# Regrouping the thirteen selected-row tiles of the last feed-forward layer, with the semaphores that count their gathers

A Trainium2 kernel in raw Bass, reviewed for correctness before it was run.

## The reference

~~~python
import numpy as np
import jax
import jax.numpy as jnp
def _softmax(x, axis=-1):
    return jax.nn.softmax(x, axis=axis)
def _gelu(x):
    return jax.nn.gelu(x, approximate=True)
def _silu(x):
    return jax.nn.silu(x)
def _sigmoid(x):
    return jax.nn.sigmoid(x)
def _layernorm(x, axis=-1, eps=1e-05):
    m = jnp.mean(x, axis=axis, keepdims=True)
    v = jnp.var(x, axis=axis, keepdims=True)
    return (x - m) / jnp.sqrt(v + eps)
def _scatter_add(tgt, idx, src, axis=0):
    return tgt.at[idx].add(src)
def _segment_sum(src, seg, n):
    return jax.ops.segment_sum(src, seg, n)
kernel_name = 'mk_gnn_ffn_d2_gnn_r16_f707b8'
def setup_inputs(seed: int=0):
    np.random.seed(seed)
    _w = jnp.asarray
    def _rec_inputs():
        import jax
        import jax.numpy as jnp
        _gk = jax.random.key(seed)
        x = -0.0003713 + 1 * jax.random.normal(jax.random.fold_in(_gk, 1), (3125, 256), jnp.float32)
        src = jax.random.randint(jax.random.fold_in(_gk, 2), (100000,), 0, 3125, jnp.int32)
        dst = jnp.minimum((3125 * jax.random.uniform(jax.random.fold_in(_gk, 3), (100000,)) ** 2.0).astype(jnp.int32), 49999)
        _o = jnp.argsort(dst, stable=True)
        src = src[_o]
        dst = dst[_o]
        edge_attr_64 = 0.000189758 + 1.00013 * jax.random.normal(jax.random.fold_in(_gk, 11), (100000, 64), jnp.float32)
        return (x, src, dst, edge_attr_64)
    x, src, dst, edge_attr_64 = _rec_inputs()
    def _L0_gnn_setup():
        import jax, jax.numpy as jnp
        import numpy as np
        N_NODES = 3125
        N_EDGES = 50000
        NODE_DIM = 256
        EDGE_DIM = 64
        HIDDEN = 512
        OUT_DIM = 256
        key = jax.random.key(seed)
        ks = jax.random.split(key, 6)
        node_features = jax.random.normal(ks[0], (N_NODES, NODE_DIM), dtype=jnp.float32)
        edge_index = jax.random.randint(ks[1], (2, N_EDGES), 0, N_NODES, dtype=jnp.int64)
        edge_features = jax.random.normal(ks[2], (N_EDGES, EDGE_DIM), dtype=jnp.float32)
        in_dim = EDGE_DIM + NODE_DIM
        W1 = jax.random.normal(ks[3], (in_dim, HIDDEN), dtype=jnp.float32) * (1.0 / np.sqrt(in_dim))
        b1 = jnp.zeros((HIDDEN,), dtype=jnp.float32)
        W2 = jax.random.normal(ks[4], (HIDDEN, OUT_DIM), dtype=jnp.float32) * (1.0 / np.sqrt(HIDDEN))
        b2 = jnp.zeros((OUT_DIM,), dtype=jnp.float32)
        return {'node_features': node_features, 'edge_index': edge_index, 'edge_features': edge_features, 'W1': W1, 'b1': b1, 'W2': W2, 'b2': b2}
    _L0_gnn_all = _L0_gnn_setup()
    _L0_gnn_in = {k: v for k, v in _L0_gnn_all.items() if k in ('W1', 'b1', 'W2', 'b2')}
    del _L0_gnn_all
    def _L0_ffn_setup():
        import jax, jax.numpy as jnp
        import numpy as np
        D_MODEL = 256
        N_EXPERTS = 16
        HIDDEN = 512
        SCALE = 0.02
        key = jax.random.key(seed)
        ks = jax.random.split(key, 5)
        x = jax.random.normal(ks[0], (4, 512, D_MODEL), dtype=jnp.float32)
        gate_w = jax.random.normal(ks[1], (D_MODEL, N_EXPERTS), dtype=jnp.float32) * SCALE
        gate_b = jnp.zeros((N_EXPERTS,), dtype=jnp.float32)
        w1 = jax.random.normal(ks[2], (N_EXPERTS, D_MODEL, HIDDEN), dtype=jnp.float32) * SCALE
        w2 = jax.random.normal(ks[3], (N_EXPERTS, D_MODEL, HIDDEN), dtype=jnp.float32) * SCALE
        w3 = jax.random.normal(ks[4], (N_EXPERTS, HIDDEN, D_MODEL), dtype=jnp.float32) * SCALE
        return {'x': x, 'gate_w': gate_w, 'gate_b': gate_b, 'w1': w1, 'w2': w2, 'w3': w3}
    _L0_ffn_all = _L0_ffn_setup()
    _L0_ffn_in = {k: v for k, v in _L0_ffn_all.items() if k in ('gate_w', 'gate_b', 'w1', 'w2', 'w3')}
    del _L0_ffn_all
    def _L1_gnn_setup():
        import jax, jax.numpy as jnp
        import numpy as np
        N_NODES = 3125
        N_EDGES = 50000
        IN_SIZE = 256
        OUT_SIZE = 256
        key = jax.random.key(seed)
        kx, ks, kd, kw, kb = jax.random.split(key, 5)
        x = jax.random.normal(kx, (N_NODES, IN_SIZE), dtype=jnp.float32)
        src_rand = jax.random.randint(ks, (N_EDGES - N_NODES,), 0, N_NODES)
        src = jnp.concatenate([jnp.arange(N_NODES), src_rand]).astype(jnp.int64)
        dst = jax.random.randint(kd, (N_EDGES,), 0, N_NODES).astype(jnp.int64)
        edge_index = jnp.stack([src, dst])
        bound = 1.0 / np.sqrt(IN_SIZE)
        W = jax.random.uniform(kw, (OUT_SIZE, IN_SIZE), dtype=jnp.float32, minval=-bound, maxval=bound)
        b = jax.random.uniform(kb, (OUT_SIZE,), dtype=jnp.float32, minval=-bound, maxval=bound)
        return {'x': x, 'edge_index': edge_index, 'W': W, 'b': b}
    _L1_gnn_all = _L1_gnn_setup()
    _L1_gnn_in = {k: v for k, v in _L1_gnn_all.items() if k in ('W', 'b')}
    del _L1_gnn_all
    def _L1_ffn_setup():
        import jax, jax.numpy as jnp
        import numpy as np
        B, S, D = (8, 256, 256)
        H = 4 * D
        CAPACITY = 0.5
        key = jax.random.key(seed)
        ks = jax.random.split(key, 6)
        x = jax.random.normal(ks[0], (B, S, D), dtype=jnp.float32)
        attention_mask = jnp.zeros((B, 1, 1, S), dtype=jnp.float32)
        wr = jax.random.normal(ks[1], (D, 1), dtype=jnp.float32) * 0.02
        br = jnp.zeros((1,), dtype=jnp.float32)
        w1 = jax.random.normal(ks[2], (D, H), dtype=jnp.float32) * 0.02
        b1 = jnp.zeros((H,), dtype=jnp.float32)
        w2 = jax.random.normal(ks[3], (H, D), dtype=jnp.float32) * 0.02
        b2 = jnp.zeros((D,), dtype=jnp.float32)
        return {'x': x, 'attention_mask': attention_mask, 'wr': wr, 'br': br, 'w1': w1, 'b1': b1, 'w2': w2, 'b2': b2}
    _L1_ffn_all = _L1_ffn_setup()
    _L1_ffn_in = {k: v for k, v in _L1_ffn_all.items() if k in ('attention_mask', 'wr', 'br', 'w1', 'b1', 'w2', 'b2')}
    del _L1_ffn_all
    return {'x': x, 'src': src, 'dst': dst, 'edge_attr_64': edge_attr_64, 'L0_gnn_W1': _L0_gnn_in['W1'], 'L0_gnn_b1': _L0_gnn_in['b1'], 'L0_gnn_W2': _L0_gnn_in['W2'], 'L0_gnn_b2': _L0_gnn_in['b2'], 'L0_ffn_gate_w': _L0_ffn_in['gate_w'], 'L0_ffn_gate_b': _L0_ffn_in['gate_b'], 'L0_ffn_w1': _L0_ffn_in['w1'], 'L0_ffn_w2': _L0_ffn_in['w2'], 'L0_ffn_w3': _L0_ffn_in['w3'], 'L1_gnn_W': _L1_gnn_in['W'], 'L1_gnn_b': _L1_gnn_in['b'], 'L1_ffn_attention_mask': _L1_ffn_in['attention_mask'], 'L1_ffn_wr': _L1_ffn_in['wr'], 'L1_ffn_br': _L1_ffn_in['br'], 'L1_ffn_w1': _L1_ffn_in['w1'], 'L1_ffn_b1': _L1_ffn_in['b1'], 'L1_ffn_w2': _L1_ffn_in['w2'], 'L1_ffn_b2': _L1_ffn_in['b2']}
def reference(x, src, dst, edge_attr_64, L0_gnn_W1, L0_gnn_b1, L0_gnn_W2, L0_gnn_b2, L0_ffn_gate_w, L0_ffn_gate_b, L0_ffn_w1, L0_ffn_w2, L0_ffn_w3, L1_gnn_W, L1_gnn_b, L1_ffn_attention_mask, L1_ffn_wr, L1_ffn_br, L1_ffn_w1, L1_ffn_b1, L1_ffn_w2, L1_ffn_b2):
    import jax
    import jax.numpy as jnp
    def _L0_gnn_ref(node_features, edge_index, edge_features, W1, b1, W2, b2):
        import jax, jax.numpy as jnp
        import numpy as np
        N_NODES = 3125
        N_EDGES = 50000
        NODE_DIM = 256
        EDGE_DIM = 64
        HIDDEN = 512
        OUT_DIM = 256
        tgt = edge_index[1]
        agg = jax.ops.segment_sum(edge_features, tgt, num_segments=N_NODES)
        counts = jax.ops.segment_sum(jnp.ones((edge_features.shape[0],), edge_features.dtype), tgt, num_segments=N_NODES)
        agg = agg / jnp.maximum(counts, 1.0)[:, None]
        combined = jnp.concatenate([agg, node_features], axis=1)
        h = jax.nn.relu(combined @ W1 + b1)
        out = h @ W2 + b2
        return out
    def _L0_ffn_ref(x, gate_w, gate_b, w1, w2, w3):
        import jax, jax.numpy as jnp
        import numpy as np
        D_MODEL = 256
        N_EXPERTS = 16
        HIDDEN = 512
        SCALE = 0.02
        n_experts = w1.shape[0]
        logits = jnp.einsum('bsd,de->bse', x, gate_w) + gate_b
        probs = jax.nn.softmax(logits, axis=-1)
        top_probs, top_idx = jax.lax.top_k(probs, 2)
        top_probs = top_probs / jnp.sum(top_probs, axis=-1, keepdims=True)
        dispatch = jnp.sum(jax.nn.one_hot(top_idx, n_experts, dtype=x.dtype) * top_probs[..., None], axis=-2)
        h1 = jnp.einsum('bsd,edh->bseh', x, w1)
        h2 = jnp.einsum('bsd,edh->bseh', x, w2)
        hidden = jax.nn.silu(h1) * h2
        expert_out = jnp.einsum('bseh,eho->bseo', hidden, w3)
        return jnp.einsum('bseo,bse->bso', expert_out, dispatch)
    def _L1_gnn_ref(x, edge_index, W, b):
        import jax, jax.numpy as jnp
        import numpy as np
        N_NODES = 3125
        N_EDGES = 50000
        IN_SIZE = 256
        OUT_SIZE = 256
        N = x.shape[0]
        src, dst = (edge_index[0], edge_index[1])
        deg = jnp.zeros((N,), dtype=x.dtype).at[src].add(1.0)
        dinv = deg ** (-0.5)
        loop = jnp.arange(N, dtype=src.dtype)
        src_sl = jnp.concatenate([src, loop])
        dst_sl = jnp.concatenate([dst, loop])
        coef = dinv[src_sl] * dinv[dst_sl]
        msg = x[dst_sl] * coef[:, None]
        agg = jax.ops.segment_sum(msg, src_sl, num_segments=N)
        return jax.nn.relu(agg @ W.T + b)
    def _L1_ffn_ref(x, attention_mask, wr, br, w1, b1, w2, b2):
        import jax, jax.numpy as jnp
        import numpy as np
        B, S, D = (8, 256, 256)
        H = 4 * D
        CAPACITY = 0.5
        b, s, d = x.shape
        weights = (jnp.einsum('bsd,do->bso', x, wr) + br)[..., 0]
        k = max(1, int(CAPACITY * s))
        kk = k - 1 if k > 1 else 1
        _, idx = jax.lax.top_k(weights, k)
        sel_idx = idx[:, :kk]
        sel = jnp.take_along_axis(x, sel_idx[:, :, None], axis=1)
        h = jax.nn.gelu(jnp.einsum('bkd,dh->bkh', sel, w1) + b1)
        y = jnp.einsum('bkh,hd->bkd', h, w2) + b2
        w_sel = jnp.take_along_axis(weights, sel_idx, axis=1)
        y = y * w_sel[..., None]
        batch_idx = jnp.arange(b)[:, None]
        processed = jnp.zeros_like(x).at[batch_idx, sel_idx].set(y)
        return processed + x
    edge_index = jnp.stack([src, dst])
    x = x + _L0_gnn_ref(_layernorm(x, axis=-1), edge_index, edge_attr_64, L0_gnn_W1, L0_gnn_b1, L0_gnn_W2, L0_gnn_b2)
    x = x + _L0_ffn_ref(_layernorm(x, axis=-1)[None], L0_ffn_gate_w, L0_ffn_gate_b, L0_ffn_w1, L0_ffn_w2, L0_ffn_w3)[0]
    x = x + _L1_gnn_ref(_layernorm(x, axis=-1), edge_index, L1_gnn_W, L1_gnn_b)
    x = x + _L1_ffn_ref(_layernorm(x, axis=-1)[None], L1_ffn_attention_mask, L1_ffn_wr, L1_ffn_br, L1_ffn_w1, L1_ffn_b1, L1_ffn_w2, L1_ffn_b2)[0]
    return x
_drawn_inputs = setup_inputs
def setup_inputs(seed=0):
    import zlib
    import numpy as np
    out = dict(_drawn_inputs(seed))
    spreads = {'L0_gnn_b1': (0.0, 0.1),
     'L0_gnn_b2': (0.0, 0.1),
     'L0_ffn_gate_b': (0.0, 0.8),
     'L1_ffn_b1': (0.0, 0.8),
     'L1_ffn_b2': (0.0, 0.8)}
    factors = {'L0_ffn_gate_w': 4.335,
     'L0_ffn_w1': 4.048,
     'L0_ffn_w2': 3.996,
     'L0_ffn_w3': 3.994,
     'L1_ffn_wr': 4.474,
     'L1_ffn_w1': 5.894,
     'L1_ffn_w2': 5.362,
     'L1_gnn_b': 2.804}
    for name, (base, spread) in spreads.items():
        noise = np.random.default_rng([zlib.crc32(name.encode()), seed]).standard_normal(out[name].shape)
        drawn = base * np.exp(spread * noise) if base else spread * noise
        out[name] = jnp.asarray(drawn.astype(out[name].dtype))
    for name, factor in factors.items():
        out[name] = (out[name] * factor).astype(out[name].dtype)
    return out
~~~

## The kernel before

This version passed the check below.

Parts that the change does not touch are left out, as marked.

~~~python
from contextlib import ExitStack
import concourse.bass as bass
from concourse import mybir
ALU = mybir.AluOpType
ACT = mybir.ActivationFunctionType
AX = mybir.AxisListType
F32 = mybir.dt.float32
BF16 = mybir.dt.bfloat16
F16 = mybir.dt.float16
I32 = mybir.dt.int32
U32 = mybir.dt.uint32
N = 3125
NT = 25
D = 256
NE = 100000
E0 = 782
EL = NE - 127 * E0
EC = 784
CH = 782
SL = 1848
SLP = 1920
NSB = SLP // 128
NB8 = SL // 8
KT = 44
KR = 126
GE = 1024
NG = 98
NQ = NG + NT - 1
LASTROW = (NE - GE) // 8
PADS = NG * GE - NE
RA = 8
G_ALL = 24
DB = 6
NX = 16
HID = 512
NS = 64
SC = 1024
PADNODE = 4095
YS = 1024.0
KEEP = 1561
NR = 13
LNEPS = 1e-5
NW = 3
LANE0 = (0, 22, 43)
RG = 4
NAB = 8
AB0 = 2
NEV = 4
OHR = 8
ABANK = (5, 7, 1)
SUM_AT, SQ_AT, XT_AT, PART_AT = 4, 20, 41, 47
NCS = EC // 8
OHS = ((0, 9), (9, 18), (18, NT))
G0 = 4
HB = 28600
SHIFTS = (27, 23, 19, 15, 11, 7, 3, 0)
GROUPS = [list(range(a, min(a + 4, NT))) for a in range(0, NT, 4)]
COMB = [list(range(a, min(a + 2, NT))) for a in range(0, NT, 2)]
NSY = 3
NYV = 8
GROUPS3 = [list(range(a, min(a + 4, NR))) for a in range(0, NR, 4)]
NGR = len(GROUPS)
PASSES = [list(range(0, 10)), list(range(10, 19)), list(range(19, 25))]
PAIRS = [[p[i:i + 2] for i in range(0, len(p), 2)] for p in PASSES]
ALL_PAIRS = [pr for p in PAIRS for pr in p]
NP_ = len(ALL_PAIRS)
TBANK = [7] * 10 + [7, 0, 1]
OBANK = [3] * 5 + [6] * 5 + [6, 2, 7]
RS1 = 1
RS2 = RS1 + NGR
RS3 = RS2 + len(COMB)
(V_CST, V_STA, V_DF, V_NM0, V_IDX, V_YIDX, V_SHIFT0, V_COLS, V_M, V_SLOT, V_SLOT1, V_SLOT2, V_EI, V_IDS, V_DEG, V_DINV, V_TWO, V_RID,
 V_GID, V_SID) = range(1, 21)
P_STA, P_CNT, P_ROW, P_POS, P_CW, P_IDS, P_TWO, P_RID = range(1, 9)
A_CNT, A_EXP, A_CW, A_DEG = range(1, 5)
class Cut:
    def __init__(self, arena, at=0):
        self.arena, self.at = arena, at
    def __call__(self, shape, dt=F32):
        n = 1
        for s in shape:
            n *= s
        words = n if dt not in (BF16, F16) else (n + 1) // 2
        assert self.at + words <= HB, (self.at, words)
        v = self.arena[:, self.at:self.at + words]
        self.at += words
        if dt in (BF16, F16):
            v = v.bitcast(dt)[:, 0:n]
        elif dt != F32:
            v = v.bitcast(dt)
        if len(shape) == 2:
            v = v.rearrange("p (a b) -> p a b", b=shape[1])
        elif len(shape) == 3:
            v = v.rearrange("p (a b c) -> p a b c", b=shape[1], c=shape[2])
        return v
class Lane:
    def __init__(self, e):
        self.e, self.got, self.n, self.at = e, {}, {}, None
    def wait_ge(self, sem, val):
        if val > self.got.get(sem.name, 0):
            self.e.wait_ge(sem, val)
            self.got[sem.name] = val
    def done(self, ins, sem):
        ins.then_inc(sem, 1)
        self.n[sem.name] = self.n.get(sem.name, 0) + 1
        self.at = (sem, self.n[sem.name])
        return self.at
    def hold(self):
        if self.at:
            self.wait_ge(*self.at)
def bc(ap, axis, n):
    v = ap.unsqueeze(axis)
    shape = list(v.shape)
    shape[axis] = n
    return v.broadcast_to(shape)
def row(v):
    return v.rearrange("(a n) -> a n", a=1)
# ... lines 118 to 125 left out
def y_rows(k):
    return min(KR * (k + 1), NT * 128)
def part_slot(h):
    return PART_AT + 4 * h // 3
def before_slot(i, q):
    return G0 + ((NB8 - G0) * (4 * i + q)) // (4 * NS)
def program(nc, x, src, dst, attr, gW1, gb1, gW2, gb2, gate_w, gate_b, ew1, ew2, ew3,
            cW, cb, amask, wr, br, fw1, fb1, fw2, fb2, out):
    ctx = ExitStack()
    with ctx:
        def sb(name, shape, dt=F32):
            return ctx.enter_context(nc.sbuf_tensor(name, shape, dt))
        def sem(name):
            return ctx.enter_context(nc.semaphore(name))
        def sems(name, n):
            return [sem(f"{name}{i}") for i in range(n)]
        PS = [ctx.enter_context(nc.psum_tensor(f"ps{i}", [128, 512], F32)) for i in range(8)]
        X = sb("X", [128, NT, D])
        XB = sb("XB", [128, NT, D])
# ... lines 145 to 168 left out
        CB = sb("CB", [128, SLP], BF16)
        BB = sb("BB", [128, SLP], BF16)
# ... lines 171 to 209 left out
        tab = sb("tab", [128, 8, 15], I32)
        late = sb("late", [128, NR])
        slo = sb("slo", [128, EC], BF16)
        shi = sb("shi", [128, EC], BF16)
# ... lines 214 to 218 left out
        xt_d = nc.dram_tensor("xt_scr", [NT * 128, D], F32).ap()
        y2_d = nc.dram_tensor("y2_scr", [NT * 256, D], F32).ap()
        a_d = nc.dram_tensor("a_scr", [SL * 75 * 128], F16).ap()
        xh_d = nc.dram_tensor("xh_scr", [NT * 128, D], F32).ap()
        x3_d = nc.dram_tensor("x3_scr", [NT * 128, D], F32).ap()
        y_d = nc.dram_tensor("y_scr", [NT * 128, 512], F16).ap()
        dc_d = nc.dram_tensor("dc_scr", [CH * 128], I32).ap()
        sc_d = nc.dram_tensor("sc_scr", [CH * 128], I32).ap()
        cnt_d = nc.dram_tensor("cnt_scr", [SLP], F32).ap()
        dp_d = nc.dram_tensor("dp_scr", [NG * GE], I32).ap()
# ... lines 229 to 257 left out
        TOP = HB - 3 * SLP
# ... lines 259 to 270 left out
        CT = ca([2, 512])
# ... lines 272 to 275 left out
        HT = ca([2, 4, 512])
# ... lines 277 to 286 left out
        M = ca([NX, NT, 2], BF16)
# ... lines 288 to 339 left out
        HT3 = ca([8, 512])
        xg = ca([NR, D])
        ohr = ca([8, 128, 4], BF16)
        x3g = ca([NR, D])
        yz = ca([2, D])
        cmp3 = ca([15, NT], BF16)
# ... lines 346 to 358 left out
        pl = ca([NT], I32)
        hi1 = ca([NT, NR], BF16)
        rid = ca([NT, 2 * NR], BF16)
        ids = ca([NR])
        gid = ca([NR], U32)
        sid = ca([NR], U32)
        wg = ca([NR])
        p3 = pos3.rearrange("p a b -> p (a b)")
        assert ca.at <= KT * 256 + NT * 256
# ... lines 368 to 381 left out
        st_x3, st_out, st_fin = sem("st_x3"), sem("st_out"), sem("st_fin")
        ld_xg = sems("ld_xg", len(GROUPS3))
        g_iota = sem("g_iota")
        (a_part, a_seg, a_cry, a_sum, a_sq, a_rs, a_xh0, a_xt, a_ct, a_ht, a_xh1, a_xt1, a_once, a_cols, a_xT, a_silu, a_adj,
# ... lines 386 to 398 left out
        def sync_program(eng):
# ... lines 400 to 485 left out
            def adjacency_out(m):
                n = min(16, SL - 16 * m)
                e.wait_ge(a_adj, 4 * m + n // 4)
                eng.dma_start(a_d[m * 16 * 75 * 128:(m * 16 + n) * 75 * 128].rearrange("(s p b) -> p s b", p=75, b=128),
# ... lines 490 to 552 left out
            e.wait_ge(st_out, 16 * (NP_ + 1))
            e.wait_ge(st_fin, 16 * NR)
        def pool_program(eng):
            e = Lane(eng)
# ... lines 557 to 580 left out
            iota(tab[:, 7, :], [[1, 15]], g_iota, base=1)
            iota(late[:, :], [[128, NR]], g_iota, cm=1)
            eng.memset(onesb[:, :], 1.0).then_inc(g_iota, 1)
            e.wait_ge(v_once, V_STA)
            e.wait_ge(st_dp, 48)
            eng.indirect_dma_start(Di[0:NQ, :], None, dp_d.rearrange("(g c) -> g c", c=GE),
                                   bass.IndirectOffsetOnAxis(ap=gpi[0:NQ, 0:1], axis=0)).then_inc(ld_D, 16)
            e.wait_ge(v_once, V_IDX)
            e.wait_ge(st_dc, 96)
            for into, frm in ((Dg, dc_d), (Sg, sc_d)):
                for k in range(NSB):
                    e.wait_ge(p_seg, 3 * (k + NSB * (into is Sg)))
                    eng.indirect_dma_start(into[:, k, :], None, frm.rearrange("(i c) -> i c", c=128),
                                           bass.IndirectOffsetOnAxis(ap=cidx[:, k:k + 1], axis=0)).then_inc(ld_DS, 16)
            def tokens(i):
                m = lane_slot(i)
                e.wait_ge(v_once, V_IDS)
                e.wait_ge(st_xt, 16 * NGR)
                e.wait_ge(p_xT, i - 3)
                eng.indirect_dma_start(xsb[:, i % 4, :], None, xt_d,
                                       bass.IndirectOffsetOnAxis(ap=tok_in[:, m:m + 1], axis=0)).then_inc(ld_xs[i % 4], 16)
            for i in range(4):
                tokens(i)
            for i in range(NS):
                if i + 4 < NS:
                    tokens(i + 4)
                m = lane_slot(i)
                e.wait_ge(v_yb, i + 1)
                eng.indirect_dma_start(
                    y2_d, bass.IndirectOffsetOnAxis(ap=tok_out[:, m:m + 1], axis=0), yb[:, i % 4, :], None,
                    bounds_check=NT * 256 - 1, oob_is_err=False).then_inc(st_ys[i % 4], 16)
            for k in range(KT):
                for g in range((y_rows(k) - 1) // 256 + 1):
                    e.wait_ge(st_y[g % NSY], 16 * (g // NSY + 1))
                e.wait_ge(p_k, k - NYV + 1)
                for i in range(NEV):
                    e.wait_ge(st_A[i], 16 * len(range(i, (SL + 15) // 16, NEV)))
                eng.indirect_dma_start(yv[0:KR, k, :], None, y_d[0:y_rows(k), :],
                                       bass.IndirectOffsetOnAxis(ap=yidx[0:KR, k:k + 1], axis=0)).then_inc(ld_yv[k % NYV], 16)
            def results(g):
                a, b = g[0], g[-1] + 1
                e.wait_ge(v_res, b)
                eng.dma_start(xh_d[a * 128:b * 128, :].rearrange("(t p) d -> p t d", p=128), XB[:, a:b, :]).then_inc(st_x3, 16)
                eng.dma_start(x3_d[a * 128:b * 128, :].rearrange("(t p) d -> p t d", p=128), X[:, a:b, :]).then_inc(st_x3, 16)
                f = min(b, NT - 1)
                if a < f:
                    eng.dma_start(out[a * 128:f * 128, :].rearrange("(t p) d -> p t d", p=128), X[:, a:f, :]).then_inc(st_out, 16)
                if b == NT:
                    eng.dma_start(out[(NT - 1) * 128:N, :], X[0:N - (NT - 1) * 128, NT - 1, :]).then_inc(st_out, 16)
            for pr in ALL_PAIRS:
                results(pr)
            def pull(r, into, frm, sem_):
                e.wait_ge(v_once, V_GID)
                e.wait_ge(st_x3, 16 * 2 * NP_)
                e.wait_ge(p_k, KT * len(PASSES))
                eng.indirect_dma_start(into[:, r, :], None, frm,
                                       bass.IndirectOffsetOnAxis(ap=gid[:, r:r + 1], axis=0)).then_inc(sem_, 16)
            for r in range(NR):
                pull(r, xg, xh_d, ld_xg[r // 4])
            for r in range(NR):
                e.wait_ge(p_h3, 2 * r + 1)
                pull(r, x3g, x3_d, ld_xg[r // 4])
            for r in range(NR):
                e.wait_ge(v_y, r + 1)
                e.wait_ge(v_once, V_SID)
                e.wait_ge(st_out, 16 * (NP_ + 1))
                eng.indirect_dma_start(
                    out, bass.IndirectOffsetOnAxis(ap=sid[:, r:r + 1], axis=0), x3g[:, r, :], None,
                    bounds_check=N - 1, oob_is_err=False).then_inc(st_fin, 16)
        def scalar_program(eng):
            e = Lane(eng)
            e.wait_ge(ld_D, 16)
            eng.dma_start(X[:, 0:NT - 1, :], x[0:(NT - 1) * 128, :].rearrange("(t p) d -> p t d", p=128)).then_inc(ld_x, 16)
            e.wait_ge(v_pad, 4)
            eng.dma_start(X[0:N - (NT - 1) * 128, NT - 1, :], x[(NT - 1) * 128:N, :]).then_inc(ld_x, 16)
            eng.dma_start(w1a, gW1[0:64, :]).then_inc(ld_w0, 16)
            eng.dma_start(w1b, gW1[64:320, :].rearrange("(k p) n -> p k n", p=128)).then_inc(ld_w0, 16)
            eng.dma_start(w2g, gW2.rearrange("(k p) n -> p k n", p=128)).then_inc(ld_w0, 16)
            eng.dma_start(b1g[:, :], gb1.rearrange("(c p) -> p c", p=128), allow_slow_non_contiguous=True).then_inc(ld_w0, 16)
            eng.dma_start(b2g[:, :], row(gb2).broadcast_to([128, D])).then_inc(ld_w0, 16)
            eng.dma_start(gw[:, :, :], gate_w.rearrange("(k p) n -> p k n", p=128)).then_inc(ld_w0, 16)
            eng.dma_start(gb[:, :], row(gate_b).broadcast_to([128, NX])).then_inc(ld_w0, 16)
            def normalize(t, sem_):
                eng.activation(XB[:, t, :], X[:, t, :], ACT.Identity, bias=nm[:, t:t + 1],
                               scale=rs[:, t:t + 1]).then_inc(sem_, 1)
            def x_turned(t):
                e.wait_ge(p_xt, t + 1)
                eng.activation(XB[:, t, :], PS[7][:, 0:256], ACT.Identity).then_inc(a_xt, 1)
            def parts_out(*units):
                for u in units:
                    e.wait_ge(p_part, units[-1] + 1)
                    e.wait_ge(a_xt, GROUPS[u // 4][-1] + 1)
                    eng.activation(part_of(u // 4, u % 4), PS[u % 4][:, 0:128 * len(GROUPS[u // 4])], ACT.Identity).then_inc(a_part, 1)
            e.wait_ge(p_once, P_CNT)
            for q in range(4):
                ins = eng.activation(counts[0:1, 480 * q:480 * q + 480], PS[q][0:1, 0:480], ACT.Identity)
            ins.then_inc(a_once, 1)
            e.wait_ge(v_goff, 2)
            for m in range(NQ):
                if XT_AT + 1 <= m < XT_AT + 1 + NT:
                    x_turned(m - XT_AT - 1)
                for u in range(4 * NGR):
                    if m == part_slot(2 * u + 1) + 1 and u % 4 != 2:
                        parts_out(*((u,) if u % 4 < 2 else (u - 1, u)))
                window = eng.value_load(hqi[0:1, m:m + 1], min_val=0, max_val=NT - 1)
                e.wait_ge(p_seg, m + 1)
                if m + 1 < NQ:
                    eng.activation(carry[:, m % 2, :], PS[4 + m % 3][:, 0:65], ACT.Identity,
                                   scale=keep[:, m + 1:m + 2]).then_inc(a_cry, 1)
                e.wait_ge(a_seg, m)
                eng.activation(agg[:, bass.ds(window, 1), :].rearrange("p a b -> p (a b)"), PS[4 + m % 3][:, 0:65],
                               ACT.Identity).then_inc(a_seg, 1)
                for t in range(2 * (m - SUM_AT), min(2 * (m - SUM_AT) + 2, NT)):
                    if t >= 0:
                        e.wait_ge(ld_x, 32)
                        eng.activation(XB[:, t, :], X[:, t, :], ACT.Identity, scale=1.0 / D,
                                       accum_out=mv[:, t, 0:1]).then_inc(a_sum, 1)
                for t in range(2 * (m - SQ_AT), min(2 * (m - SQ_AT) + 2, NT)):
                    if t >= 0:
                        e.wait_ge(v_once, V_NM0)
# ... lines 701 to 752 left out
            for h in range(2):
                to = (CB, BB)[h]
                for q in range(4):
                    n = min(512, SLP - 512 * q)
                    e.wait_ge(p_cols, 4 * h + q + 1)
                    eng.activation(to[:, 512 * q:512 * q + n], PS[4 + q % 2][:, 0:n], ACT.Identity).then_inc(a_cols, 1)
# ... lines 759 to 784 left out
            eng.activation(dinv[:, :], dinv[:, :], ACT.Sqrt).then_inc(a_once, 1)
            for gi, g in enumerate(COMB):
                a, b = g[0], g[-1] + 1
                e.wait_ge(v_ag2, b)
# ... lines 789 to 791 left out
                for t in g:
# ... lines 793 to 796 left out
                    eng.activation(yhl[:, t, 0:256], XB[:, t, :], ACT.Identity, scale=YS).then_inc(a_yh, 1)
            for q, pr in enumerate(ALL_PAIRS):
                a, b, n = pr[0], pr[-1] + 1, 128 * len(pr)
                for t in pr:
# ... lines 801 to 813 left out
            def selected_turned(gi):
                n = 128 * len(GROUPS3[gi])
                for c in range(2):
                    e.wait_ge(p_xt3, 2 * gi + c + 1)
# ... lines 818 to 820 left out
            selected_turned(0)
            for gi, g in enumerate(GROUPS3):
                n = 128 * len(g)
                for c in range(8):
                    e.wait_ge(p_h3, 8 * gi + c + 1)
                    if gi:
                        e.wait_ge(p_y3, GROUPS3[gi - 1][-1] + 1)
                    eng.activation(HT3[:, c, 0:n], PS[3 + c % 2][:, 0:n], ACT.Gelu_apprx_tanh,
                                   bias=fb1c[:, c:c + 1]).then_inc(a_h3, 1)
                if gi + 1 < len(GROUPS3):
                    selected_turned(gi + 1)
        def vector_program(eng):
# ... lines 833 to 873 left out
            e.hold()
            e.done(eng.tensor_scalar(goff, tmp, 128.0, float(LASTROW), ALU.mult, ALU.min), v_goff)
            own(eng.tensor_tensor(hq, ioq, tmp, ALU.subtract))
            e.hold()
# ... lines 878 to 908 left out
            def rows_of_y():
                e.wait_ge(p_once, P_ROW)
                own(eng.scalar_tensor_tensor(nod[0:KR, :], PS[2][0:KR, 0:KT], -3.0, nod[0:KR, :], ALU.mult, ALU.add))
                e.hold()
                e.done(eng.tensor_scalar(yidx[0:KR, :], nod[0:KR, :], float(NT * 128 - 1), None, ALU.min), v_once)
            def sources():
                e.wait_ge(ld_src, 32)
# ... lines 916 to 1069 left out
            e.hold()
            own(eng.tensor_scalar(ei[:, :], io64f[:, :], float(NX - 1), None, ALU.min))
            e.hold()
            own(eng.tensor_tensor(newx[:, 1:NS], ei[:, 1:NS], ei[:, 0:NS - 1], ALU.not_equal))
# ... lines 1074 to 1099 left out
            def make_until(n):
                while made[0] < min(n, NB8):
                    onehots(made[0])
                    made[0] += 1
# ... lines 1104 to 1174 left out
            def conv_pair(q):
                pr = ALL_PAIRS[q]
                e.wait_ge(ld_w1, 16 * 5)
                e.wait_ge(p_conv, pr[-1] + 1)
                for i, t in enumerate(pr):
                    e.hold()
                    own(eng.tensor_tensor(cz[:, i, :], PS[OBANK[q]][:, 256 * i:256 * i + 256], cbr[:, :], ALU.add))
# ... lines 1182 to 1193 left out
            for n in range(len(PASSES)):
# ... lines 1195 to 1199 left out
                e.hold()
                for i, t in enumerate(PASSES[n]):
                    b, h = accumulator(n, i)
                    e.wait_ge(v_yl, t + 1)
# ... lines 1204 to 1232 left out
            own(eng.memset(thr, 0))
            for r, sh in enumerate(SHIFTS):
                n = 15 if r < 7 else 7
                e.hold()
# ... lines 1237 to 1241 left out
                e.wait_ge(p_tot, r + 2)
                own(eng.tensor_scalar(hit[:, 0:n], PS[5][:, 0:n], one[:, 1:2], 0.0, ALU.is_ge, ALU.add,
                                      accum_out=one[:, 3:4]))
                e.hold()
                own(eng.tensor_copy(cand[:, 0:1], one[:, 3:4]))
                e.hold()
                own(eng.tensor_scalar(cand[:, 0:1], cand[:, 0:1], sh, None, ALU.logical_shift_left))
                e.hold()
                own(eng.tensor_tensor(thr, thr, cand[:, 0:1], ALU.bitwise_or))
            e.hold()
            own(eng.tensor_tensor(one[:, 4:5], thr.bitcast(F32), one[:, 0:1], ALU.mult))
            e.hold()
            own(eng.tensor_scalar(two[:, 0:NT], wm, one[:, 4:5], None, ALU.is_gt))
            e.done(eng.tensor_scalar(two[:, NT:2 * NT], wm, one[:, 4:5], None, ALU.is_equal), v_once)
            e.wait_ge(p_once, P_TWO)
            for i in range(2):
                own(eng.tensor_tensor_scan(inc3[:, i, :], ones[:, 0:NT], PS[6][:, i * NT:(i + 1) * NT], 0.0,
                                           ALU.mult, ALU.add))
            e.hold()
            own(eng.tensor_tensor(p3, inc3.rearrange("p a b -> p (a b)"), PS[6][:, 0:2 * NT], ALU.subtract))
            e.hold()
            own(eng.tensor_tensor(p3, p3, PS[5][:, 0:2 * NT], ALU.add))
            own(eng.tensor_scalar(one[:, 5:6], inc3[:, 0, NT - 1:NT], -1.0, float(KEEP), ALU.mult, ALU.add))
            e.hold()
            own(eng.scalar_tensor_tensor(keepm, pos3[:, 1, :], one[:, 5:6], two[:, NT:2 * NT], ALU.is_lt, ALU.mult))
            e.hold()
            own(eng.tensor_tensor(keepm, keepm, two[:, 0:NT], ALU.add))
            own(eng.scalar_tensor_tensor(vv, pos3[:, 1, :], one[:, 5:6], pos3[:, 0, :], ALU.min, ALU.add))
            e.hold()
            own(eng.scalar_tensor_tensor(vv, keepm, -4096.0, vv, ALU.mult, ALU.add))
            e.hold()
            own(eng.tensor_scalar(posi, vv, 4096.0, None, ALU.add))
            own(eng.memset(rlo, 0.0))
            e.hold()
            own(eng.tensor_scalar(pl, posi, 127, None, ALU.bitwise_and))
            e.hold()
            own(eng.tensor_copy(rlo[:, 0:NT], pl))
            own(eng.tensor_scalar(rhi, posi, 7, None, ALU.logical_shift_right))
            e.hold()
            for c in range(4):
                own(eng.tensor_tensor(ohr[:, 2 * c:2 * c + 2, :, :], bc(iob4[:, :, :], 1, 2),
                                      bc(rlo[:, 8 * c:8 * c + 8].rearrange("p (g r) -> p g r", r=4), 2, 128), ALU.is_equal))
            own(eng.tensor_tensor(hi1, bc(rhi, 2, NR), bc(io16[:, 0:NR], 1, NT), ALU.is_equal))
            e.hold()
            own(eng.tensor_scalar(rid[:, :, 0:NR], hi1, iop[:, 0:1], None, ALU.mult))
            e.done(eng.tensor_tensor(rid[:, :, NR:2 * NR], hi1, bc(iob25[:, :], 2, NR), ALU.mult), v_once)
            e.wait_ge(p_once, P_RID)
            own(eng.tensor_copy(ids, PS[2][:, 0:NR]))
            e.hold()
            own(eng.scalar_tensor_tensor(ids, PS[2][:, NR:2 * NR], 128.0, ids, ALU.mult, ALU.add))
            e.hold()
            e.done(eng.tensor_copy(gid, ids), v_once)
            own(eng.tensor_scalar(late[:, :], late[:, :], float(KEEP), 100000.0, ALU.is_ge, ALU.mult))
            e.hold()
            e.done(eng.tensor_tensor(sid, ids, late[:, :], ALU.add), v_once)
            for r in range(NR):
                e.wait_ge(ld_xg[r // 4], 16 * len(GROUPS3[r // 4]))
                e.hold()
                own(eng.tensor_tensor_reduce(out=jk, in0=xg[:, r, :], in1=wrr[:, :], scale=1.0, scalar=0.0,
                                             op0=ALU.mult, op1=ALU.add, accum_out=wg[:, r:r + 1]))
                e.hold()
                own(eng.tensor_scalar(wg[:, r:r + 1], wg[:, r:r + 1], brr[:, 0:1], None, ALU.add))
            for gi, g in enumerate(GROUPS3):
                for r in g:
                    e.wait_ge(p_y3, r + 1)
                    e.hold()
                    own(eng.tensor_tensor(yz[:, r % 2, :], PS[(5, 6, 2, 7)[r % 4]][:, 0:256], fb2r[:, :], ALU.add))
                    e.wait_ge(ld_xg[gi], 32 * len(g))
                    e.hold()
                    e.done(eng.scalar_tensor_tensor(x3g[:, r, :], yz[:, r % 2, :], wg[:, r:r + 1], x3g[:, r, :],
                                                    ALU.mult, ALU.add), v_y)
        def tensor_program(eng):
            e = Lane(eng)
            e.wait_ge(v_cmp, 1)
            eng.matmul(PS[6][0:NQ, 0:1], cmpg[0:NG, :], ones[0:NG, 0:1], start=True, stop=True)
            eng.matmul(PS[7][:, 0:NQ], ones[0:NG, :], cmpg[0:NG, :], start=True, stop=True).then_inc(p_once, 1)
            def chunks_of_slots(k):
                e.wait_ge(v_cmp, k + 2)
                for q in range(4):
                    ins = eng.matmul(PS[q][0:1, 0:480], ones16[:, 0:1], flags[:, k, 480 * q:480 * q + 480],
                                     start=(k == 0), stop=(k == 6))
                if k == 6:
                    ins.then_inc(p_once, 1)
            for k in range(3):
                chunks_of_slots(k)
            e.wait_ge(v_once, V_DF)
            for hf in range(2):
                for r in range(4):
                    ins = eng.transpose(PS[4 + hf][:, r * NQ:(r + 1) * NQ], Dr[:, 4 * hf + r, :], ident[0:NQ, 0:NQ])
                ins.then_inc(p_drel, 1)
            for k in range(3, 7):
                chunks_of_slots(k)
            def x_turned(t):
                e.wait_ge(a_xh0, t + 1)
                e.wait_ge(a_xt, t)
                e.wait_ge(v_goff, 1)
                eng.transpose(PS[7][:, 0:128], XB[:, t, 0:128], ident[:, :])
                eng.transpose(PS[7][:, 128:256], XB[:, t, 128:256], ident[:, :]).then_inc(p_xt, 1)
            def x_part(h):
                u, i = h // 2, h % 2
                g, c = GROUPS[u // 4], u % 4
                e.wait_ge(v_once, V_YIDX)
                e.wait_ge(ld_w0, 16 * 7)
                e.wait_ge(a_xt, g[-1] + 1)
                e.wait_ge(a_part, u - 3)
                ins = eng.matmul(PS[c][:, 0:128 * len(g)], w1b[:, i, c * 128:(c + 1) * 128],
                                 XB[:, g[0]:g[-1] + 1, i * 128:(i + 1) * 128], start=(i == 0), stop=(i == 1))
                if i:
                    ins.then_inc(p_part, 1)
            for m in range(NQ):
                z, s, k = PS[4 + m % 3], m % DB, m // 2
                e.wait_ge(v_lo, k + 1)
                e.wait_ge(v_oh, k + 1)
# ... lines 1355 to 1376 left out
            def turn(bank, tiles, src_of, parts, sem_):
                for j, t in enumerate(tiles):
                    ins = eng.transpose(PS[bank][0:parts, j * 128:(j + 1) * 128], src_of(t), ident[:, :])
                ins.then_inc(sem_, 1)
# ... lines 1381 to 1399 left out
            for gi in range(NGR + 2):
# ... lines 1401 to 1406 left out
                if 0 < gi <= NGR:
                    g, s = GROUPS[gi - 1], (gi - 1) % 2
                    for j, t in enumerate(g):
                        z = PS[2 + 3 * (t % 2)][:, 0:256]
                        e.wait_ge(v_x1, t - 1)
# ... lines 1412 to 1425 left out
                if 0 <= gi - 2 < NGR:
                    g = GROUPS[gi - 2]
                    e.wait_ge(v_lg, gi - 2)
                    for j, t in enumerate(g):
                        for c in range(2):
                            e.wait_ge(a_xt1, 2 * (gi - 2) + c + 1)
# ... lines 1432 to 1442 left out
            for h in range(2):
                for q in range(4):
                    e.wait_ge(a_cols, 4 * h + q - 1)
                    for k in range(4 * q, min(4 * q + 4, NSB)):
                        ins = eng.transpose(PS[4 + q % 2][:, 128 * (k % 4):128 * (k % 4) + 128], (Cf, Bf)[h][:, k, :], ident[:, :])
                    ins.then_inc(p_cols, 1)
# ... lines 1449 to 1454 left out
            ins.then_inc(p_once, 1)
            for q, (a, b) in enumerate(OHS):
                e.wait_ge(v_once, (V_SLOT, V_SLOT1, V_SLOT2)[q])
                for t in range(a, b):
# ... lines 1459 to 1529 left out
            def conv_turn(q):
# ... lines 1531 to 1534 left out
                for c in range(2):
                    for j, t in enumerate(pr):
                        ins = eng.transpose(PS[TBANK[q]][:, c * 256 + j * 128:c * 256 + (j + 1) * 128],
                                            XB[:, t, c * 128:(c + 1) * 128], ident[:, :])
                ins.then_inc(p_t3, 1)
            def conv_mm(q):
                pr = ALL_PAIRS[q]
                e.wait_ge(a_ct2, q + 1)
                if q:
                    e.wait_ge(v_x3, ALL_PAIRS[q - 1][-1] + 1)
                for j, t in enumerate(pr):
                    for c in range(2):
                        ins = eng.matmul(PS[OBANK[q]][:, 256 * j:256 * j + 256], CT2[:, q % 2, c, j * 128:(j + 1) * 128],
                                         cWT[:, c, :], start=(c == 0), stop=(c == 1))
                    ins.then_inc(p_conv, 1)
            e.wait_ge(a_adj, SL // 4)
            e.wait_ge(v_yb, NS)
            for n, tiles in enumerate(PASSES):
                for k in range(KT):
                    o = n * KT + k
                    e.wait_ge(ld_ab[o % NAB], 16 * (o // NAB + 1))
                    e.wait_ge(ld_yv[k % NYV], 16 * (k // NYV + 1))
                    for i, t in enumerate(tiles):
                        b, h = accumulator(n, i)
                        if n == 1 and i > 3:
                            e.wait_ge(v_ev, 6)
                        if n == 2:
                            e.wait_ge(v_x3, 10)
                            e.wait_ge(v_ev, 10 if i < 4 else 12)
                        z = PS[b][:, 256 * h:256 * h + 256]
                        lhs = ab[0:KR, (o + AB0) % NAB, i * 128:(i + 1) * 128]
                        eng.matmul(z, lhs, yv[0:KR, k, 0:256], start=(k == 0 and h == 0), stop=False)
                        ins = eng.matmul(z, lhs, yv[0:KR, k, 256:512], start=False,
                                         stop=(k == KT - 1 and (h == 1 or i == len(tiles) - 1)))
                    ins.then_inc(p_k, 1)
                    if n and k % 8 == 3 and k < KT - 4:
                        conv_turn(5 * (n - 1) + k // 8)
                    if n and k % 8 == 7 and k < KT - 4:
                        conv_mm(5 * (n - 1) + k // 8)
            for q in range(10, NP_):
                conv_turn(q)
                conv_mm(q)
            def total(r):
                n = 1 if r == 0 else 15 if r < 8 else 7
                e.wait_ge(v_cnt3, r + 1)
                e.wait_ge(v_ev, NT)
                eng.matmul(PS[5][:, 0:n], ones[:, :], cnt3[:, 0:n], start=True, stop=True).then_inc(p_tot, 1)
            for r in range(9):
                total(r)
            e.wait_ge(v_once, V_TWO)
            eng.matmul(PS[5][:, 0:2 * NT], tri[:, :], two, start=True, stop=True)
            eng.matmul(PS[6][:, 0:2 * NT], ones[:, :], two, start=True, stop=True).then_inc(p_once, 1)
            e.wait_ge(v_once, V_RID)
            e.wait_ge(v_x3, NT)
            for t in range(NT):
                ins = eng.matmul(PS[2][:, 0:2 * NR], ohr[:, t // 4, :, t % 4], rid[:, t, :], start=(t == 0), stop=(t == NT - 1))
            ins.then_inc(p_once, 1)
            def selected_turned(gi):
                g = GROUPS3[gi]
                e.wait_ge(a_ct2, NP_)
                e.wait_ge(ld_f, 32)
                e.wait_ge(a_xt3, 2 * gi)
                for c in range(2):
                    for j, r in enumerate(g):
                        e.wait_ge(ld_xg[r // 4], 16 * len(GROUPS3[r // 4]))
                        ins = eng.transpose(PS[c][:, j * 128:(j + 1) * 128], xg[:, r, c * 128:(c + 1) * 128], ident[:, :])
                    ins.then_inc(p_xt3, 1)
            selected_turned(0)
            for gi, g in enumerate(GROUPS3):
                n, s = 128 * len(g), gi % 2
                for c in range(8):
                    z = PS[3 + c % 2]
                    e.wait_ge(a_h3, 8 * gi + c - 1)
                    for i in range(2):
                        e.wait_ge(a_xt3, 2 * gi + i + 1)
                        ins = eng.matmul(z[:, 0:n], f1[:, i, c * 128:(c + 1) * 128], XT3[:, s, i, 0:n], start=(i == 0), stop=(i == 1))
                    ins.then_inc(p_h3, 1)
                if gi + 1 < len(GROUPS3):
                    selected_turned(gi + 1)
                for j, r in enumerate(g):
                    z = PS[(5, 6, 2, 7)[r % 4]][:, 0:256]
                    e.wait_ge(v_y, r - 3)
                    e.wait_ge(v_once, V_SID)
                    for c in range(8):
                        e.wait_ge(a_h3, 8 * gi + c + 1)
                        ins = eng.matmul(z, HT3[:, c, j * 128:(j + 1) * 128], f2[:, c, :], start=(c == 0), stop=(c == 7))
                    ins.then_inc(p_y3, 1)
        block = ctx.enter_context(nc.Block())
        block.sync(sync_program)
        block.gpsimd(pool_program)
        block.scalar(scalar_program)
        block.vector(vector_program)
        block.tensor(tensor_program)
_INS = ["x", "src", "dst", "edge_attr_64", "L0_gnn_W1", "L0_gnn_b1", "L0_gnn_W2", "L0_gnn_b2", "L0_ffn_gate_w",
        "L0_ffn_gate_b", "L0_ffn_w1", "L0_ffn_w2", "L0_ffn_w3", "L1_gnn_W", "L1_gnn_b", "L1_ffn_attention_mask",
        "L1_ffn_wr", "L1_ffn_br", "L1_ffn_w1", "L1_ffn_b1", "L1_ffn_w2", "L1_ffn_b2"]
_OUTS = [((3125, 256), "float32")]
def kernel(**inputs):
    import numpy as _np
    import concourse.bacc as _bacc
    from concourse import mybir as _mybir
    from concourse.bass_utils import run_bass_kernel_spmd as _run
    nc = _bacc.Bacc("TRN2", target_bir_lowering=False, num_devices=1)
    arrays, args = {}, []
    for name in _INS:
        a = _np.ascontiguousarray(inputs[name])
        arrays[f"in_{name}_dram"] = a
        args.append(nc.dram_tensor(f"in_{name}_dram", a.shape, _mybir.dt.from_np(a.dtype), kind="ExternalInput").ap())
    for i, (shape, dtype) in enumerate(_OUTS):
        args.append(nc.dram_tensor(f"out_{i}_dram", shape, _mybir.dt.from_np(_np.dtype(dtype)), kind="ExternalOutput").ap())
    program(nc, *args)
    r = _run(nc, [arrays], core_ids=[0])
    return r.results[0]["out_0_dram"]
~~~

## The change

The selected rows of the last layer are thirteen tiles, handled in groups of up to four. The change puts the single-tile group first instead of last, so the tensor engine can start its transposes and the first matmuls as soon as one gathered tile has landed. A table `IN3` maps each tile to its group. It replaces `r // 4` wherever a gather signals a group's semaphore or an engine waits on it.

~~~diff
--- before.py
+++ after.py
@@ -57,9 +57,10 @@
 GROUPS = [list(range(a, min(a + 4, NT))) for a in range(0, NT, 4)]
 COMB = [list(range(a, min(a + 2, NT))) for a in range(0, NT, 2)]
 NSY = 3
 NYV = 8
-GROUPS3 = [list(range(a, min(a + 4, NR))) for a in range(0, NR, 4)]
+GROUPS3 = [[0]] + [list(range(a, a + 4)) for a in range(1, NR, 4)]
+IN3 = [gi for gi, g in enumerate(GROUPS3) for _ in g]
 NGR = len(GROUPS)
 PASSES = [list(range(0, 10)), list(range(10, 19)), list(range(19, 25))]
 PAIRS = [[p[i:i + 2] for i in range(0, len(p), 2)] for p in PASSES]
 ALL_PAIRS = [pr for p in PAIRS for pr in p]
@@ -635,12 +636,12 @@
                 e.wait_ge(p_k, KT * len(PASSES))
                 eng.indirect_dma_start(into[:, r, :], None, frm,
                                        bass.IndirectOffsetOnAxis(ap=gid[:, r:r + 1], axis=0)).then_inc(sem_, 16)
             for r in range(NR):
-                pull(r, xg, xh_d, ld_xg[r // 4])
+                pull(r, xg, xh_d, ld_xg[IN3[r]])
             for r in range(NR):
                 e.wait_ge(p_h3, 2 * r + 1)
-                pull(r, x3g, x3_d, ld_xg[r // 4])
+                pull(r, x3g, x3_d, ld_xg[IN3[r]])
             for r in range(NR):
                 e.wait_ge(v_y, r + 1)
                 e.wait_ge(v_once, V_SID)
                 e.wait_ge(st_out, 16 * (NP_ + 1))
@@ -1294,9 +1295,9 @@
             own(eng.tensor_scalar(late[:, :], late[:, :], float(KEEP), 100000.0, ALU.is_ge, ALU.mult))
             e.hold()
             e.done(eng.tensor_tensor(sid, ids, late[:, :], ALU.add), v_once)
             for r in range(NR):
-                e.wait_ge(ld_xg[r // 4], 16 * len(GROUPS3[r // 4]))
+                e.wait_ge(ld_xg[IN3[r]], 16 * len(GROUPS3[IN3[r]]))
                 e.hold()
                 own(eng.tensor_tensor_reduce(out=jk, in0=xg[:, r, :], in1=wrr[:, :], scale=1.0, scalar=0.0,
                                              op0=ALU.mult, op1=ALU.add, accum_out=wg[:, r:r + 1]))
                 e.hold()
@@ -1595,9 +1596,9 @@
                 e.wait_ge(ld_f, 32)
                 e.wait_ge(a_xt3, 2 * gi)
                 for c in range(2):
                     for j, r in enumerate(g):
-                        e.wait_ge(ld_xg[r // 4], 16 * len(GROUPS3[r // 4]))
+                        e.wait_ge(ld_xg[IN3[r]], 16 * len(GROUPS3[IN3[r]]))
                         ins = eng.transpose(PS[c][:, j * 128:(j + 1) * 128], xg[:, r, c * 128:(c + 1) * 128], ident[:, :])
                     ins.then_inc(p_xt3, 1)
             selected_turned(0)
             for gi, g in enumerate(GROUPS3):
~~~

## The check

The check is the build for the chip, then a run in the instruction-level simulator with its race detector on. The run must end, and the outputs must be finite and agree with the reference within bounds. The ways it can end:

A. it passes
B. a data race: two accesses to the same memory (SBUF, PSUM or DRAM) that nothing orders, a PSUM bank conflict among them
C. a semaphore race: a wait that different increments can meet, or an increment or clear that is not ordered with a wait and can change what the wait sees
D. deadlock or hang: instructions wait on each other for ever, whether the build finds the cycle, the simulator stops, or the run times out
E. NaN or inf turns up in an output or on the way
F. wrong values: finite, but they differ from the reference by more than the check allows
G. a read of memory that was never written or still holds another tile's data, or an access out of bounds
H. the build refuses the kernel: no space, an operand or instruction that the hardware rules do not allow, or a check of the builder such as low-precision accumulation
I. the chip stops the program with an error

## The review, before the run

**The new tables.** `GROUPS3` becomes [0], [1..4], [5..8], [9..12], and `IN3` is 0,1,1,1,1,2,2,2,2,3,3,3,3. There are still four groups, so `ld_xg` still has four semaphores. All visible uses of `ld_xg[r // 4]` are converted.

**Safe: PSUM for the outputs.** Banks `(5, 6, 2, 7)[r % 4]` stay distinct inside each group (6,2,7,5 for tiles 1–4). Reuse is guarded by `e.wait_ge(v_y, r - 3)`. The earlier users of banks 5, 6 and 2 are closed by `V_SID`.

**Safe: transposes and h.** Banks 0/1 are guarded by `a_xt3 >= 2 * gi`. Banks 3/4 are guarded by `a_h3 >= 8 * gi + c - 1`. Four tiles fill 512 fp32 columns, exactly one bank.

**Safe: HT3 and XT3.** `HT3` is rewritten only after `p_y3 >= GROUPS3[gi - 1][-1] + 1`. An `XT3` half is rewritten two groups later, after ScalarE has seen all the intervening `p_h3`.

**Safe: progress.** `p_h3` totals 32. The largest pull wait is 2·12+1 = 25, met by group 3's first product. VectorE's `32 * len(g)` for group 1 needs pull 4 (`p_h3 >= 9`), for group 2 pull 8 (17), and for group 3 pull 12 (25). Each is reached before the tensor engine needs the matching `v_y`. No cycle is found.

**Least trusted: the two rounds of gathers on one semaphore.** `pull(r, xg, xh_d, ld_xg[IN3[r]])` and `pull(r, x3g, x3_d, ld_xg[IN3[r]])` add 16 each to the same semaphore. The first-round waits ask for `16 * len(GROUPS3[IN3[r]])`. That proves the `xg` tiles have landed only if no `x3g` pull of the group can complete before all of its `xg` pulls.

The only line that separates the rounds is `e.wait_ge(p_h3, 2 * r + 1)`, which the change leaves alone. Under the old grouping it fitted exactly:
- Tile 4, the first of group 1, waited for 9.
- Tile 8 waited for 17.
- Tile 12 waited for 25.

Each value is the first product of the tile's own group. That product follows `selected_turned(gi)`, which waits for all the group's `xg` gathers.

Under the new grouping a group's first tile needs 8·gi+1, but gets less:
- Tile 1 needs 9 and waits for 3. Tiles 2 and 3 wait for 5 and 7.
- Tile 5 needs 17 and waits for 11. Tiles 6 and 7 wait for 13 and 15.
- Tile 9 needs 25 and waits for 19. Tiles 10 and 11 wait for 21 and 23.

Group 0 alone raises `p_h3` to 8, after waiting only for `ld_xg[0] >= 16`. `selected_turned(1)`, with its wait for `ld_xg[1] >= 64`, comes after those eight products. GpSimd may therefore issue the `x3g` pulls of tiles 1, 2 and 3 on `ld_xg[1]` while `xg` gathers 1–4 are still in flight. The value 64 can then come from three `xg` gathers plus one `x3g` gather, or from partial engine completions of several.

TensorE's transposes and VectorE's `tensor_tensor_reduce` would then read an `xg` tile that has not landed. Nothing else closes this: the other waits in `pull` (`V_GID`, `st_x3`, `p_k`) all precede the first round.

Sharing the GpSimd queue does not help. The Trainium skill's page "DMA: Bandwidth & Descriptors" says that DMAs on one queue are not ordered in completion, and that two in flight on one semaphore can satisfy a wait early. Elsewhere the kernel rotates semaphores (`ld_yv[k % NYV]`, `ld_xs[i % 4]`) for overlapping DMAs.

The simulator may land the gathers in order and give right numbers, but a detector that asks which increments can meet the wait should object. The repair is to make the `x3g` pull wait for `8 * IN3[r] + 1`, or to give the second round its own semaphores.

**Numerics.** Row order and arithmetic are unchanged.

Chances: A 7%, B 6%, C 82%, D 1%, E 0.5%, F 1%, G 1.5%, H 0.5%, I 0.5%.

Forecast: C

## The result

The version failed with a semaphore race.

~~~text
SemaphoreRace: Pool (I-8618) increments semaphore 172:ld_xg1 from 64 to 80 and is not ordered after DVE (I-16537)'s wait for it >= 64, which can be met by Pool (I-8577) (incremented it to 16), Pool (I-8580) (incremented it to 32), Pool (I-8583) (incremented it to 48), Pool (I-8586) (incremented it to 64) and also by Pool (I-8580) (incremented it to 32), Pool (I-8583) (incremented it to 48), Pool (I-8586) (incremented it to 64) and this update: on hardware the wait may pass after either.
~~~

## The repair

A later version passed the same check. Against the failing version:

~~~diff
--- before.py
+++ after.py
@@ -54,18 +54,19 @@
 G0 = 4
 HB = 28600
 SHIFTS = (27, 23, 19, 15, 11, 7, 3, 0)
 GROUPS = [list(range(a, min(a + 4, NT))) for a in range(0, NT, 4)]
 COMB = [list(range(a, min(a + 2, NT))) for a in range(0, NT, 2)]
 NSY = 3
 NYV = 8
 GROUPS3 = [[0]] + [list(range(a, a + 4)) for a in range(1, NR, 4)]
 IN3 = [gi for gi, g in enumerate(GROUPS3) for _ in g]
+AHEAD3 = 5
 NGR = len(GROUPS)
 PASSES = [list(range(0, 10)), list(range(10, 19)), list(range(19, 25))]
 PAIRS = [[p[i:i + 2] for i in range(0, len(p), 2)] for p in PASSES]
 ALL_PAIRS = [pr for p in PAIRS for pr in p]
 NP_ = len(ALL_PAIRS)
 TBANK = [7] * 10 + [7, 0, 1]
 OBANK = [3] * 5 + [6] * 5 + [6, 2, 7]
 RS1 = 1
 RS2 = RS1 + NGR
@@ -632,28 +633,30 @@
                 results(pr)
             def pull(r, into, frm, sem_):
                 e.wait_ge(v_once, V_GID)
                 e.wait_ge(st_x3, 16 * 2 * NP_)
                 e.wait_ge(p_k, KT * len(PASSES))
                 eng.indirect_dma_start(into[:, r, :], None, frm,
                                        bass.IndirectOffsetOnAxis(ap=gid[:, r:r + 1], axis=0)).then_inc(sem_, 16)
             for r in range(NR):
                 pull(r, xg, xh_d, ld_xg[IN3[r]])
-            for r in range(NR):
+            for r in range(AHEAD3):
                 e.wait_ge(p_h3, 2 * r + 1)
-                pull(r, x3g, x3_d, ld_xg[IN3[r]])
+                pull(r, x3g, x3_d, ld_xs[IN3[r]])
             for r in range(NR):
                 e.wait_ge(v_y, r + 1)
                 e.wait_ge(v_once, V_SID)
                 e.wait_ge(st_out, 16 * (NP_ + 1))
                 eng.indirect_dma_start(
                     out, bass.IndirectOffsetOnAxis(ap=sid[:, r:r + 1], axis=0), x3g[:, r, :], None,
                     bounds_check=N - 1, oob_is_err=False).then_inc(st_fin, 16)
+                if r + AHEAD3 < NR:
+                    pull(r + AHEAD3, x3g, x3_d, ld_xs[IN3[r + AHEAD3]])
         def scalar_program(eng):
             e = Lane(eng)
             e.wait_ge(ld_D, 16)
             eng.dma_start(X[:, 0:NT - 1, :], x[0:(NT - 1) * 128, :].rearrange("(t p) d -> p t d", p=128)).then_inc(ld_x, 16)
             e.wait_ge(v_pad, 4)
             eng.dma_start(X[0:N - (NT - 1) * 128, NT - 1, :], x[(NT - 1) * 128:N, :]).then_inc(ld_x, 16)
             eng.dma_start(w1a, gW1[0:64, :]).then_inc(ld_w0, 16)
             eng.dma_start(w1b, gW1[64:320, :].rearrange("(k p) n -> p k n", p=128)).then_inc(ld_w0, 16)
             eng.dma_start(w2g, gW2.rearrange("(k p) n -> p k n", p=128)).then_inc(ld_w0, 16)
@@ -1301,19 +1304,19 @@
                 own(eng.tensor_tensor_reduce(out=jk, in0=xg[:, r, :], in1=wrr[:, :], scale=1.0, scalar=0.0,
                                              op0=ALU.mult, op1=ALU.add, accum_out=wg[:, r:r + 1]))
                 e.hold()
                 own(eng.tensor_scalar(wg[:, r:r + 1], wg[:, r:r + 1], brr[:, 0:1], None, ALU.add))
             for gi, g in enumerate(GROUPS3):
                 for r in g:
                     e.wait_ge(p_y3, r + 1)
                     e.hold()
                     own(eng.tensor_tensor(yz[:, r % 2, :], PS[(5, 6, 2, 7)[r % 4]][:, 0:256], fb2r[:, :], ALU.add))
-                    e.wait_ge(ld_xg[gi], 32 * len(g))
+                    e.wait_ge(ld_xs[gi], 16 * (NS // 4 + len(g)))
                     e.hold()
                     e.done(eng.scalar_tensor_tensor(x3g[:, r, :], yz[:, r % 2, :], wg[:, r:r + 1], x3g[:, r, :],
                                                     ALU.mult, ALU.add), v_y)
         def tensor_program(eng):
             e = Lane(eng)
             e.wait_ge(v_cmp, 1)
             eng.matmul(PS[6][0:NQ, 0:1], cmpg[0:NG, :], ones[0:NG, 0:1], start=True, stop=True)
             eng.matmul(PS[7][:, 0:NQ], ones[0:NG, :], cmpg[0:NG, :], start=True, stop=True).then_inc(p_once, 1)
             def chunks_of_slots(k):
~~~

## Which parts matter

Each of these was run through the same check:

- only the part of the repair at lines 63 to 63 (from `NGR = len(GROUPS)`) of the failing version: failed with a semaphore race, as before
- only the part of the repair at lines 1310 to 1310 (from `e.wait_ge(ld_xg[gi], 32 * len(g))`) of the failing version: failed with a semaphore race, as before
- the repair without its part at lines 641 to 643 (from `for r in range(NR):`) of the failing version: failed with a semaphore race, as before
- the repair without its part at lines 651 to 651 (from `def scalar_program(eng):`) of the failing version: deadlocked ("DeadlockException: Deadlock detected! / simulate(): machine quiescent with 40 timeline(s) still parked — deadlock: /   core 0 I-16586: parked on SemWait { wait: SyncWait { sync_type: semaphore, id: 150, ant_name: Some("ld_xs2"), wait_mode: sem_ge_imm, wait_value: Some(320), wait_reg: None }, receive_overhead_ns: 11 }")
- the repair without its part at lines 1310 to 1310 (from `e.wait_ge(ld_xg[gi], 32 * len(g))`) of the failing version: deadlocked ("DeadlockException: Deadlock detected! / simulate(): machine quiescent with 40 timeline(s) still parked — deadlock: /   core 0 I-13188: parked on SemWait { wait: SyncWait { sync_type: semaphore, id: 253, ant_name: Some("p_h3"), wait_mode: sem_ge_imm, wait_value: Some(17), wait_reg: None }, receive_overhead_ns: 4 }")

## Why

**The fault.** Each `ld_xg` semaphore counts two rounds of gathers. Both `pull(r, xg, xh_d, ld_xg[IN3[r]])` and `pull(r, x3g, x3_d, ld_xg[IN3[r]])` add 16. The first-round readers wait for `16 * len(GROUPS3[IN3[r]])`, which is 64 for group 1. That value proves the four `xg` tiles landed only if no second-round gather of the group can add to it earlier.

The rounds are separated only by `e.wait_ge(p_h3, 2 * r + 1)`, which the change left alone.
- Before, the first tiles of the later groups were 4, 8 and 12. They waited for 9, 17 and 25, which is 8·gi+1, the first product of their own group. The tensor engine issues that product after `selected_turned(gi)`, which waits for all the group's `xg` gathers.
- Now the first tiles are 1, 5 and 9. They wait for 3, 11 and 19, which products of the group before already reach.

For group 1, group 0's eight products need, of the `ld_xg` counts, only `ld_xg[0]` at 16, and `selected_turned(1)` comes after them. GpSimd can therefore issue tile 1's `x3g` gather with nothing having shown that the `xg` gathers of tiles 1 to 4 are complete.

**The message.** In Pool order `ld_xg1` receives the `xg` gathers of tiles 1, 2, 3 and 4, then the `x3g` gather of tile 1. Those are the increments to 16, 32, 48 and 64, and the one "from 64 to 80". `Lane` drops repeated waits, so the vector engine's only wait for 64 on `ld_xg1` is the one of trip `r` = 1. It can be met by the four `xg` gathers, or by the last three and the `x3g` gather.

In the old grouping the vector engine's wait was not itself ordered before the second round. It was unambiguous because, before any second-round gather of a group was issued, the tensor engine had already waited for all of that group's first-round increments.

**The repair.** The `x3g` gathers move to `ld_xs[IN3[r]]`, the token semaphores. Each of those already holds 16 · 16 = 256 from the 64 token gathers. The vector engine then waits for `16 * (NS // 4 + len(g))`: 272 for group 0, 320 for the others. `ld_xg` now carries only the `xg` gathers, and 16 per tile is its whole total, so no other set of increments can meet the wait. This cures the fault.

**The runs of parts.**
- Without the part at 641 to 643, the first loop still issues all thirteen `x3g` pulls on `ld_xg` and the race remains. This repair needs that part.
- The line at 1310 must move with it. Without it the vector engine waits for 32 on `ld_xg[0]`, which only reaches 16. `v_y` stays 0, and the tensor engine stops before tile 4's output at `e.wait_ge(v_y, r - 3)`. Group 2's first product comes later in its code, so `p_h3` never reaches 17. The parked wait fits the scalar engine's at group 2, chunk 0.
- Without the part at 651, the `x3g` gathers of tiles 5 to 12 are never issued, and `ld_xs2` stays at 256 against 320.
- `AHEAD3` alone, or line 1310 alone, leaves the race.

`AHEAD3` and the interleaving with the output scatters are needed only because the first loop was shortened. They reorder the work and do not bear on the race. A smaller repair would keep the loop over `NR`, use `ld_xs[IN3[r]]` in it and change line 1310 (not run). Another would wait for `8 * IN3[r] + 1` on `p_h3` (not run).

**Not settled.** The tool reports one wait. By the same arithmetic the tensor engine's wait on `ld_xg1` and the waits on group 2 were open too, but no run shows them. Group 3 reads as closed: `p_h3` reaches 17 only after the tensor engine's wait for `v_y` at 1 before tile 4's output, and `v_y` rises only after the vector engine's loop has waited for all the `xg` gathers. Whether the values would have been right is not shown either.

## On a chip

Yes, it could do harm: a wait could pass before an `xg` tile has fully landed, and the transposes or the `tensor_tensor_reduce` could then read stale bytes and give wrong rows with no error. This rests on the Trainium skill's page "DMA: Bandwidth & Descriptors", which reports stale reads on trn2 when two DMAs in flight share a semaphore. How often it would happen here is not shown, since tile 1's second gather is issued only after some of group 0's products.

## The review in hindsight

The review was right in the letter and in the place. The deciding step was to set the unchanged `e.wait_ge(p_h3, 2 * r + 1)` against the new groups: "Tile 1 needs 9 and waits for 3." It then placed `selected_turned(1)` after group 0's eight products. Its alternative set, "three `xg` gathers plus one `x3g` gather", is the second set in the tool's message.

It also checked why the old numbers worked (tiles 4, 8 and 12 against 9, 17 and 25), which showed that a line outside the diff depended on the old grouping.

Of its two proposed repairs, separate semaphores for the second round is in substance what the passing version does, with old semaphores reused. The other was not run. Its figures for tiles 9 to 11 left out the tensor engine's wait for `v_y` before tile 4's output, which closes group 3. The verdict rested on group 1, and no real flaw shows in the steps that decided it.

## What to carry to other kernels

When a change regroups tiles, look for unchanged waits whose constants encode the old grouping, such as a threshold in `r` that happened to equal the first product of the tile's group. When two rounds of DMAs share one semaphore, a wait for the first round's total is sound only if every second-round DMA is issued after something has waited for all the first round; recompute that with the new numbers. A separate semaphore per round lets a wait for a whole round ask for that semaphore's full total. The issuing loop and the waiting line must move together: here each half alone raced or deadlocked.
